# A change to a kernel

A Trainium2 kernel in raw Bass. Each change is traced through the code before it is run; then its result is given, and at the end why.

## The inputs

From the reference program:

~~~python
kernel_name = 'mk_macaron_d2_jaxref_r8_84f7f8'
~~~

The reference program's inputs, by name, type and shape:

~~~text
L0_attn_x: float32 [2, 1024, 128]
L0_attn_Wq: float32 [128, 128]
L0_attn_Wk: float32 [128, 128]
L0_attn_Wv: float32 [128, 128]
L0_attn_Wo: float32 [128, 128]
L0_attn_Wg: float32 [16, 128]
L0_attn_bg: float32 [16]
L0_ffn_Wr: float32 [128, 8]
L0_ffn_br: float32 [8]
L0_ffn_W1: float32 [8, 128, 128]
L0_ffn_b1: float32 [8, 128]
L0_ffn_W2: float32 [8, 128, 128]
L0_ffn_b2: float32 [8, 128]
L1_attn_Wq: float32 [128, 128]
L1_attn_bq: float32 [128]
L1_attn_Wk: float32 [128, 128]
L1_attn_bk: float32 [128]
L1_attn_Wv: float32 [128, 128]
L1_attn_bv: float32 [128]
L1_attn_gamma: float32 [128]
L1_attn_beta: float32 [128]
L1_ffn_Wr: float32 [128, 8]
L1_ffn_W1: float32 [8, 128, 512]
L1_ffn_b1: float32 [8, 512]
L1_ffn_W2: float32 [8, 512, 128]
L1_ffn_b2: float32 [8, 128]
~~~

## The kernel

This version passes the check below. Parts that the changes do not touch are left out, as marked.

~~~python
from contextlib import ExitStack
import concourse.bass as bass
from concourse import mybir
ALU = mybir.AluOpType
ACT = mybir.ActivationFunctionType
AX = mybir.AxisListType
F32 = mybir.dt.float32
BF16 = mybir.dt.bfloat16
U32 = mybir.dt.uint32
I32 = mybir.dt.int32
P = 128
B, S = 2, 1024
N = B * S
T = N // P
TB = S // P
E = 8
CAP = N // E
F1 = 512
FB = F1 // P
NT = T + E - 1
H, DH = 16, 8
EPS = 1e-5
QSCALE = DH ** -0.5
BIG = 65536.0
# ... lines 25 to 27 left out
NG = H // 4
GR = B * NG
# ... lines 30 to 37 left out
LEAD = 2
VD = 1
VG = 3
AEND = 12
# ... lines 42 to 54 stand in the diff
        ("a1_wq", P), ("a1_wk", P), ("a1_wv", P), ("a1_bv", P), ("a1_gamma", P), ("a1_beta", P),
    ):
        COLS[name] = (at, width)
        at += width
    return at
# ... lines 60 to 65 stand in the diff
def units_of(group):
    return [(4 * group + g, h) for h in range(2) for g in range(4)]
def tiles_of_unit(h):
    return range(HQ * h, HQ * (h + 1))
def attention_turns():
    turns, last = [], None
    for hh, h in [x for G in range(GR) for x in units_of(G)]:
        for n, i in enumerate(tiles_of_unit(h)):
# ... lines 74 to 80 left out
def attention_plan():
    turns = attention_turns()
    plan, at, held = [], 0, []
# ... lines 84 to 86 left out
    ahead = turns.index(("M", 3, 0)) + 1 + LEAD
    rest = len(turns) - ahead
    while at < ahead:
        plan.append(turns[at])
# ... lines 91 to 115 left out
def macaron_kernel(nc, x_in, params, f1_pack, f1_b2, out):
    with ExitStack() as ctx:
        def sb(name, shape, dt=F32):
            return ctx.enter_context(nc.sbuf_tensor(name, shape, dt))
        def sem(name):
            return ctx.enter_context(nc.semaphore(name))
        X = sb("X", [P, T, P])
        XN = sb("XN", [P, T, P + 1])
        XNT = sb("XNT", [P, N])
        C = sb("C", [P, NCOL])
        TRI = sb("TRI", [P, P], BF16)
        ONES = sb("ONES", [P, P], BF16)
# ... lines 128 to 135 left out
        LG = sb("LG", [P, T, E])
        LMAX = sb("LMAX", [P, T])
        EX = sb("EX", [P, T, E])
        SUM = sb("SUM", [P, T])
        GATE = sb("GATE", [P, T])
        HIT = sb("HIT", [P, T * E])
        NTH = sb("NTH", [P, T * E])
        MASK = sb("MASK", [P, E, T])
        MASKB = sb("MASKB", [P, E * T], BF16)
        INCL = sb("INCL", [P, E * T])
        POS = sb("POS", [P, E * T])
        PRD = sb("PRD", [P, E, T])
        SLOT = sb("SLOT", [P, T])
        PLACE = sb("PLACE", [P, T])
        KEPT = sb("KEPT", [P, T])
        SCAT = sb("SCAT", [P, T])
# ... lines 152 to 162 stand in the diff
        ARENA = sb("ARENA", [P, 32768])
        class Carve:
            def __init__(self):
                self.at = 0
            def __call__(self, *shape):
# ... lines 168 to 170 left out
                a = ARENA[:, self.at:self.at + size]
                self.at += size
                assert self.at <= 32768
                return a
            def bf(self, size):
                a = ARENA[:, self.at:self.at + size // 2].bitcast(BF16)
                self.at += size // 2
                assert self.at <= 32768
# ... lines 179 to 182 left out
        XG = m(T * P).rearrange("p (t d) -> p t d", t=T)
        YG = m(T * P).rearrange("p (t d) -> p t d", t=T)
        XS = m(NT * (P + 1)).rearrange("p (t d) -> p t d", t=NT)
        XST = m(NT * P)
        EO = m(NT * P).rearrange("p (t d) -> p t d", t=NT)
# ... lines 188 to 205 left out
        MD = m(NPT * P).rearrange("p (r n) -> p r n", r=NPT)
        ZT = m(2 * S).rearrange("p (r n) -> p r n", r=2)
        m.at = max(m.at, SPLIT + 7 * 512 + 2 * 3 * N // 2)
# ... lines 209 to 224 left out
        PS = ctx.enter_context(nc.psum_tensor("PS", [P, 8, 512], F32))
        sx = [nc.dram_tensor("slots_x", [T * P, P], F32, kind="Internal").ap()] * 2
        sx += [nc.dram_tensor(f"slots_x{k}", [NT * P, P + 1], F32, kind="Internal").ap() for k in (2, 3)]
# ... lines 228 to 231 left out
        def col(name, k=None, n=None):
            at, width = COLS[name]
            if k is None:
                return C[:, at:at + width]
            return C[:, at + k:at + k + n]
# ... lines 237 to 247 left out
        dve_step = sem("dve_step")
# ... lines 249 to 257 left out
        xt_copied = sem("xt_copied")
        logits_done = sem("logits_done")
        lg_ready = sem("lg_ready")
        ex_ready = sem("ex_ready")
        mask_ready = sem("mask_ready")
        counts_done = sem("counts_done")
        index_ready = sem("index_ready")
        gath_ready = sem("gath_ready")
        owner_ready = sem("owner_ready")
        xg_ready = sem("xg_ready")
        scattered = sem("scattered")
# ... lines 269 to 320 left out
        z_scaled = sem("z_scaled")
# ... lines 322 to 378 left out
        def _(sp):
            for a in range(0, T, 4):
                sp.dma_start(X[:, a:a + 4, :], x_rows[:, a:a + 4, :]).then_inc(x_loaded[a // 4], 16)
# ... lines 382 to 393 left out
            def moe(kind, k):
                sp.wait_ge(scattered, 16 * T * (k + 1))
                for c, (a, b) in enumerate(chunks_of(kind)):
                    width = P if kind == "ffn0" else P + 1
                    sp.dma_start(XS[:, a:b, 0:width], sx_rows[k][:, a:b, :]).then_inc(xs_loaded[c], 16)
                if kind == "ffn0":
                    for e in range(E):
                        sp.wait_ge(eo_copied, before(k, E, NT) + e + 1)
                        sp.dma_start(sy_rows[:, 2 * e:2 * e + 2, :], EO[:, 2 * e:2 * e + 2, :]).then_inc(eo_stored, 16)
                    return
                sp.wait_ge(y_scattered, 16 * NT * (k - 1))
                for c in range(T // 4):
                    sp.dma_start(YG[:, 4 * c:4 * c + 4, :], ty_rows[:, 4 * c:4 * c + 4, :]).then_inc(y_loaded[c], 16)
            def soft():
# ... lines 408 to 437 left out
                for r in range(3):
                    sp.dma_start(K3[MR + r:MR + r + 1, :, :, :].rearrange("o r g n -> o (r g n)"),
                                 ONES[0:Q3R * 4 * S // P, :]).then_inc(ones_loaded, 16)
# ... lines 441 to 447 left out
                for x in plan:
# ... lines 449 to 455 left out
                    if x[0] == "V" and x[1] % NS == NS - 1:
                        G = x[1] // NS
                        if G + Q3R < GR:
# ... lines 459 to 461 left out
            for kind, ln, k in STAGES:
                if kind in ("ffn0", "ffn1"):
                    moe(kind, k)
                elif kind == "lin":
# ... lines 466 to 468 left out
            for t in range(0, T, 4):
                sp.wait_ge(x_updated, T * 3 + t + 4)
                sp.dma_start(out_rows[:, t:t + 4, :], X[:, t:t + 4, :]).then_inc(out_stored, 16)
            sp.wait_ge(out_stored, 16 * T // 4)
# ... lines 473 to 479 stand in the diff
                    for t in range(4 * c, 4 * c + 4):
                        i = nc.tensor.matmul(PS[:, 2, t * E:(t + 1) * E], XNT[:, t * P:(t + 1) * P], wr,
                                             start=True, stop=True)
                    return i
                def gates(c):
                    pe.wait_ge(rest_loaded, 16)
# ... lines 486 to 516 stand in the diff
                    a, b = chunks[c]
                    pe.wait_ge(xs_loaded[c], 16 * (k + 1 if c < 4 else k - 1))
                    if c >= 2:
                        pe.wait_ge(xs_copied, nb + c - 1)
                    for t in range(a, b):
                        i = nc.tensor.transpose(PS[:, c % 2, (t - a) * P:(t - a + 1) * P], XS[:, t, 0:P], ident)
                    i.then_inc(xs_turned, 1)
                base = before(k, E, NT)
                if kind == "ffn0":
                    pe.wait_ge(ffn0_loaded, 16)
                    w1, w2 = col("f0_w1"), col("f0_w2")
                    def up(e):
# ... lines 529 to 531 left out
                        nc.tensor.matmul(PS[:, 4 + e % 2, 0:CAP], w1[:, e * P:(e + 1) * P],
                                         XST[:, e * CAP:(e + 1) * CAP], start=True, stop=True).then_inc(hid_done, 1)
# ... lines 534 to 553 left out
                pe.wait_ge(owner_ready, k - 1)
# ... lines 555 to 586 left out
            def linear(ln):
                pe.wait_ge(xt_copied, 4 * ln + 4)
# ... lines 589 to 649 left out
            def soft(ln):
                pe.wait_ge(xt_copied, 4 * ln + 4)
# ... lines 652 to 664 left out
                def wait_slot(n):
# ... lines 666 to 670 left out
                    else:
                        pe.wait_ge(z_scaled, 2 * k + i + 1)
# ... lines 673 to 684 left out
                for x in plan:
# ... lines 686 to 703 left out
                    elif kind == "M":
                        pe.wait_ge(m_split, maxima_number[k, i] + 1)
                        at, width = unit_columns(i)
                        o = PS[0:width, bank, 0:P // 2].bitcast(BF16)
                        nc.tensor.transpose(o, M3[:, k % 4, at:at + width], IDB[:, :]).then_inc(m_turned, 1)
                    elif kind == "T":
                        pe.wait_ge(z_copied, 4 * (k + 1))
                        for c in range(8 * i, 8 * i + 8):
                            src = ZT[:, :, :].rearrange("p a (r c) -> p c a r", c=16)[:, c]
# ... lines 713 to 726 left out
                    elif kind == "V":
# ... lines 728 to 734 left out
                        if diag is None:
# ... lines 736 to 741 left out
                        for lo, hi, what in parts:
                            if what == "masked":
                                pe.wait_ge(b_masked, masked_before(k + 1))
                            for g in range(4):
                                b, h = head_number(4 * G + g)
                                r = (4 * k + g) % NPT
                                v, width = V9[:, b * TB + j, h, :], 9
                                probs = PT[:, r, lo:hi]
                                if what == "denominator":
                                    v, width = ONE8, 32
                                elif what == "masked":
                                    v, width, probs = v[:, 0:DH], DH, MD[:, r, :]
                                ins = nc.tensor.matmul(PS[32 * g:32 * g + width, 7, lo:hi], v, probs,
                                                       start=(what == "denominator" and st in (0, TB)),
                                                       stop=(j == TB - 1), skip_group_check=True)
                        ins.then_inc(pv_done, 1)
# ... lines 758 to 764 stand in the diff
                    linear(ln)
                else:
                    soft(ln)
        @block.scalar
        def _(act):
# ... lines 770 to 782 left out
            def norm_turned(ln, after_soft):
                ahead = ln in (0, 2, 4)
                if ahead:
                    std(0)
                for c in range(T // 4):
                    if ahead and c + 1 < T // 4:
                        std(c + 1)
                    if ln == 2 and c == 0:
                        copy_y(1)
                    if after_soft and c == T // 4 - 1:
                        std(c)
                    if not ahead and (not after_soft or c == T // 4 - 1):
                        std(c)
# ... lines 796 to 803 stand in the diff
                    a, b = chunks[c]
                    act.wait_ge(xs_turned, nb + c + 1)
                    nc.scalar.copy(XST[:, a * P:b * P], PS[:, c % 2, 0:(b - a) * P]).then_inc(xs_copied, 1)
                copy_turned(0)
                copy_turned(1)
                base = before(k, E, NT)
                if kind == "ffn0":
                    for e in range(E):
# ... lines 812 to 816 left out
                        nc.scalar.activation(HG[:, e % 2, 0:CAP], PS[:, 4 + e % 2, 0:CAP], ACT.Relu,
                                             bias=col("f0_b1", e, 1)).then_inc(hid_active, 1)
                    return
                act.wait_ge(w_loaded, 16 * (E + 1))
                act.wait_ge(owner_ready, k - 1)
                def copy_w1(i):
                    owner = act.value_load(OWNERI[0:1, i:i + 1], min_val=0, max_val=E - 1)
                    if i >= 2:
                        act.wait_ge(hid_done, base + i - 1)
                    nc.scalar.copy(W1[:, i % 2, :], WT[:, bass.ds(owner * WB, F1)]).then_inc(w1_copied, 1)
                copy_w1(0)
                for i in range(NT):
# ... lines 829 to 832 left out
                    act.wait_ge(hid_biased, (k - 2) * NT + i + 1)
# ... lines 834 to 836 left out
            def linear():
                for c in range(4):
                    act.wait_ge(g_done, c + 1)
                    nc.scalar.activation(GT[:, c * 512:(c + 1) * 512], PS[:, 4 + c, :], ACT.Sigmoid,
                                         bias=col("a0_bg")).then_inc(g_ready, 1)
                for n in range(8):
# ... lines 843 to 852 left out
                    nc.scalar.activation(power, PS[:, bank, :], ACT.Exp, scale=scale).then_inc(exq_done, 1)
                copy_y(0)
            def soft():
                act.wait_ge(v9_ones, 1)
                nc.scalar.activation(BQS[:, :], col("a1_bq"), ACT.Copy, scale=S ** -0.5).then_inc(act_step, 1)
                act.wait_ge(act_step, 1)
                for n in range(8):
# ... lines 860 to 864 left out
                    nc.scalar.activation(QF[:, n % 4, :], PS[:, n % 4, :], ACT.Identity,
                                         bias=(BQS[:, :], col("a1_bk"))[w], scale=(S ** -0.5, 1.0)[w]).then_inc(qf_done, 1)
                    act.wait_ge(qf_done, n + 1)
                    nc.scalar.copy(PART[:, w, 0, four], QF[:, n % 4, :]).then_inc(part0_done, 1)
                for x in plan:
                    kind, k, i = x
                    if kind == "M":
# ... lines 872 to 875 left out
                        width = unit_columns(i)[1]
# ... lines 877 to 907 left out
        def _(dve):
            steps = [0]
            def link(ins):
                steps[0] += 1
                ins.then_inc(dve_step, 1)
                dve.wait_ge(dve_step, steps[0])
            stds = 0
            def stats(src, t):
                return nc.vector.bn_stats(STATS[:, t, :], src[:, t, :])
            def aggregated(c, last_stats):
                link(last_stats)
# ... lines 919 to 926 left out
            def inverse(c, number):
                dve.wait_ge(std_ready, number)
                r = RSTD[:, 4 * c:4 * c + 4]
                link(nc.vector.reciprocal(r, r))
            def norm(c, last_stats):
                inverse(c, variances(c, last_stats))
            def write_xn(c):
# ... lines 934 to 940 stand in the diff
                    for c in range(T // 4):
                        this = number
                        if c + 1 < T // 4:
                            number = variances(c + 1, before_norm(c + 1))
                        inverse(c, this)
                        write_xn(c)
                    return
# ... lines 948 to 953 stand in the diff
                nc.vector.tensor_copy(IDB[:, :], col("ident")).then_inc(consts_made, 1)
                nc.vector.memset(ONES[:, :], 1.0).then_inc(consts_made, 1)
                ids = col("ids")
                nc.vector.tensor_copy(FILL[:, P:P + 1].bitcast(U32), ids[:, T:T + 1]).then_inc(fill_made, 1)
                nc.vector.tensor_copy(XN[:, :, P:P + 1].rearrange("p t o -> p (t o)").bitcast(U32), ids[:, 0:T]
                                      ).then_inc(ids_made, 1)
            def after_load(c):
# ... lines 961 to 963 left out
                for t in range(4 * c, 4 * c + 4):
                    last = stats(X, t)
                return last
            def add_expert(k, t):
# ... lines 968 to 971 left out
                nc.vector.scalar_tensor_tensor(out=X[:, t, :], in0=YG[:, t, :], scalar=EFF[:, t:t + 1],
                                               in1=X[:, t, :], op0=ALU.mult, op1=ALU.add).then_inc(x_updated, 1)
# ... lines 974 to 1006 left out
            def after_soft(c):
                dve.wait_ge(z_scaled, GR)
# ... lines 1009 to 1012 left out
                return stats_of(X, c)
            def whole_chunks(piece):
                if piece == 0:
                    dve.wait_ge(z_scaled, GR // 2)
                if piece == 16:
                    dve.wait_ge(z_scaled, 3 * GR // 4)
# ... lines 1019 to 1026 left out
                elif 5 <= piece < 13 or 19 <= piece < 23:
                    c, part = divmod(piece - 5, 4) if piece < 13 else (2, piece - 19)
                    if part == 0:
                        scaled(c)
                    elif part == 1:
                        dve.wait_ge(first_roots, 1 if piece < 13 else 3)
                        attention_added(c)
                    elif part == 2:
                        aggregated(c, stats_of(X, c)).then_inc(first_vars, 1)
# ... lines 1036 to 1110 stand in the diff
                    dve.wait_ge(ffn0_loaded, 16)
                    for e in range(E):
                        dve.wait_ge(eo_done, base + e + 1)
                        nc.vector.tensor_tensor(
                            EO[:, 2 * e:2 * e + 2, :],
                            PS[:, 6 + e % 2, 0:2 * P].rearrange("p (s d) -> p s d", s=2),
                            col("f0_b2", e * P, P).unsqueeze(1).to_broadcast([P, 2, P]), ALU.add
                        ).then_inc(eo_copied, 1)
                else:
                    dve.wait_ge(w_loaded, 16 * (E + 1))
                    dve.wait_ge(owner_ready, k - 1)
                    owner = {}
                    def biased(i):
                        owner[i] = dve.value_load(OWNERI[0:1, i:i + 1], min_val=0, max_val=E - 1)
# ... lines 1125 to 1127 left out
                        b1 = WT[:, bass.ds(owner[i] * WB + F1 + FB * P, FB)].unsqueeze(2).to_broadcast([P, FB, P])
                        nc.vector.tensor_tensor(HB[:, i % 2, :].rearrange("p (f n) -> p f n", f=FB),
                                                PS[:, 4 + i % 2, :].rearrange("p (f n) -> p f n", f=FB), b1,
                                                ALU.add).then_inc(hid_biased, 1)
                    biased(0)
                    for i in range(NT):
                        if i + 1 < NT:
                            biased(i + 1)
                        dve.wait_ge(eo_done, base + i + 1)
                        nc.vector.tensor_tensor(EO[:, i, :], PS[:, 6 + i % 2, 0:P], B2[:, bass.ds(owner[i] * P, P)],
                                                ALU.add).then_inc(eo_copied, 1)
            def linear():
# ... lines 1140 to 1151 left out
                for n in range(B * DH):
# ... lines 1153 to 1162 left out
                    if n + 1 < B * DH:
                        nc.vector.tensor_tensor_scan(ST[:, n % 2, :], GT[:, b * S:(b + 1) * S], in_bank(n), 0.0,
                                                     ALU.mult, ALU.add).then_inc(state_done, 1)
                n, low, high = B * DH - 1, slice(0, 512), slice(512, S)
                gate, state = GT[:, S:2 * S], ST[:, n % 2, :]
                nc.vector.tensor_tensor_scan(state[:, low], gate[:, low], in_bank(n)[:, low], 0.0,
                                             ALU.mult, ALU.add).then_inc(state_done, 1)
                dve.wait_ge(state_done, n + 1)
                nc.vector.tensor_tensor_scan(state[:, high], gate[:, high], in_bank(n)[:, high], state[:, 511:512],
                                             ALU.mult, ALU.add).then_inc(state_done, 1)
# ... lines 1173 to 1175 left out
            def soft():
# ... lines 1177 to 1185 left out
                for c in range(4):
                    dve.wait_ge(vproj_done, c + 1)
                    nc.vector.tensor_tensor(
# ... lines 1189 to 1191 left out
                        ALU.add).then_inc(v9_ready, 1)
                z_steps = 0
                for x in plan:
                    kind, k, i = x
                    if kind == "A":
# ... lines 1197 to 1200 left out
                        nc.vector.tensor_reduce(NM[:, k % 4, i:i + 1],
                                                PS[:, slot:slot + 2, :].rearrange("p b n -> p (b n)"),
                                                AX.X, ALU.max, negate=True).then_inc(a_max, 1)
                    elif kind == "Z":
                        whole_chunks(k)
                    elif kind == "T":
# ... lines 1207 to 1211 left out
                        if 2 * k + i >= 1:
                            dve.wait_ge(z_scaled, 2 * k + i)
                        link(nc.vector.reciprocal(RD[:, :, :], ps[:, :, :, 8]))
                        nc.vector.tensor_tensor(zz, ps[:, :, :, 0:DH],
                                                RD[:, :, :].unsqueeze(3).to_broadcast([P, 8, 4, DH]),
# ... lines 1217 to 1223 stand in the diff
                        return after_moe(k, c)
                elif kind == "lin":
                    linear()
                    before_norm = after_linear
                else:
                    soft()
                    before_norm = after_soft
            for t in range(T):
                add_expert(3, t)
# ... lines 1233 to 1248 stand in the diff
                        pool.indirect_dma_start(ty, bass.IndirectOffsetOnAxis(ap=XS[:, i, P:P + 1].bitcast(U32), axis=0),
# ... lines 1250 to 1256 stand in the diff
                                            bass.IndirectOffsetOnAxis(ap=GATHI[:, t:t + 1], axis=0),
                                            bounds_check=slots - 1, oob_is_err=False).then_inc(gathered[t], 16)
            def linear():
                for n in range(B * DH):
# ... lines 1261 to 1266 left out
                    nc.gpsimd.tensor_tensor(QS[:, n % 8, 0:w], QT[:, b * S:b * S + w], ST[:, n % 2, 0:w], ALU.mult
                                            ).then_inc(qs_done, 1)
            def soft():
# ... lines 1270 to 1289 left out
                for c in range(T // 4):
                    four = X[:, 4 * c:4 * c + 4, :]
                    beta = col("a1_beta").unsqueeze(1).to_broadcast([P, 4, P])
                    nc.gpsimd.tensor_tensor(four, four, beta, ALU.add).then_inc(beta_added, 1)
                def inverse_roots(low, high, count):
                    pool.wait_ge(first_vars, count)
# ... lines 1296 to 1306 left out
                for x in plan:
# ... lines 1308 to 1310 left out
                    if kind == "S":
# ... lines 1312 to 1321 left out
                        nc.gpsimd.tensor_tensor(m2, rest, m1, ALU.subtract).then_inc(m_split, 1)
# ... lines 1323 to 1334 left out
            for kind, ln, k in STAGES:
                if kind in ("ffn0", "ffn1"):
                    moe(kind, k)
                elif kind == "lin":
# ... lines 1339 to 1341 left out
def kernel(**inputs):
    import numpy as np
    import concourse.bacc as _bacc
    from concourse.bass_utils import run_bass_kernel_spmd as _run
    g = {k: np.asarray(v) for k, v in inputs.items()}
    x = np.ascontiguousarray(g["L0_attn_x"].reshape(N, P))
    f = np.float32
    def rows(v):
        return np.broadcast_to(v.reshape(1, -1), (P, v.size))
    k, q = np.arange(P)[:, None], np.arange(P)[None, :]
    w1, w2 = g["L1_ffn_W1"], g["L1_ffn_W2"]
    part = {
        "ident": (k == q).astype(f), "tri": -(k > q).astype(f),
# ... lines 1355 to 1361 stand in the diff
        "a1_bq": g["L1_attn_bq"][:, None], "a1_bk": g["L1_attn_bk"][:, None],
        "f0_w1": g["L0_ffn_W1"].transpose(1, 0, 2).reshape(P, E * P),
        "f0_w2": g["L0_ffn_W2"].transpose(1, 0, 2).reshape(P, E * P),
        "f0_b2": rows(g["L0_ffn_b2"]),
        "a0_wq": g["L0_attn_Wq"].T, "a0_wk": g["L0_attn_Wk"].T,
        "a0_wg": np.repeat(g["L0_attn_Wg"].T, DH, axis=1),
        "a0_wv": np.repeat(g["L0_attn_Wv"].T.reshape(P, H, DH).transpose(0, 2, 1)[..., None], DH, axis=3).reshape(P, DH * P),
        "a0_wo": g["L0_attn_Wo"].T.reshape(H, 2, 4, P).transpose(2, 1, 0, 3).reshape(P, P),
        "hsum": (np.arange(32)[None, None, :] == 16 * np.arange(2)[None, :, None] + np.arange(P)[:, None, None] // DH
                 ).astype(f).reshape(P, 64),
        "a1_wq": g["L1_attn_Wq"].T, "a1_wk": g["L1_attn_Wk"].T, "a1_wv": g["L1_attn_Wv"].T,
        "a1_bv": rows(g["L1_attn_bv"]), "a1_gamma": rows(g["L1_attn_gamma"]), "a1_beta": rows(g["L1_attn_beta"]),
    }
    for name, (_, width) in COLS.items():
        assert part[name].shape == (P, width), (name, part[name].shape)
    params = np.ascontiguousarray(np.concatenate([part[name] for name in COLS], axis=1))
    pack = np.ascontiguousarray(np.concatenate([
        w1, w2.reshape(E, FB, P, P).transpose(0, 2, 1, 3).reshape(E, P, FB * P),
        g["L1_ffn_b1"].reshape(E, FB, P).transpose(0, 2, 1)], axis=2))
    b2 = np.ascontiguousarray(rows(g["L1_ffn_b2"]))
# ... lines 1382 to 1388 left out
~~~

## The check

Each version is built for the chip and then run in the instruction-level simulator with its race detector on. The run must end, and the outputs must be finite and agree with the reference within bounds. A version can fail by a data race, a semaphore race, a deadlock, NaN or inf, wrong values, a read of memory that it has not written, or a refusal by the build. The simulator fills memory that was never written with NaN and refuses most reads of bytes that still belong to an earlier tile. The race detector takes semaphore waits and drains, with what follows from them, as order. Queue order serves between TensorE's matmuls and transposes, except in the row-tile case below; on another engine it does not order a compute instruction's write after an earlier compute instruction's read, whatever the distance. It also counts as data races, when nothing orders them, two engines on one PSUM bank and 32-partition quadrant, reads included; two matmuls from different row tiles of one tiling mode into one bank and quadrant; and two Pool instructions in which different Q7 cores both read or both write the same 16 partitions, the cores being counted from each operand's start partition. A wait on an engine's compute instruction covers its earlier compute instructions. Most reads of SBUF or PSUM bytes last written under another tensor's name are refused, padding included.

## Change 1, to the kernel above

~~~diff
--- before.py
+++ after.py
@@ -42,13 +42,15 @@
 STEPS = [(0, j) for j in range(TB)] + [(1, j) for j in range(TB)]
 NS = len(STEPS)
 Z0 = 3
+HALVES = ((0, T // 2), (T // 2, T))
+PARTS = (HALVES, HALVES, HALVES, ((0, T),))
 ZSTEPS = [GR // 2 * NS + Z0 + n for n in range(16)] + [3 * GR // 4 * NS + Z0 + n for n in range(9)]
 ROOTS = {4: (0, 8, 2), 13: (0, 8, 4), 18: (8, 12, 5), 23: (8, 12, 6)}
 COLS = {}
 def _columns():
     at = 0
     for name, width in (
-        ("ident", P), ("tri", P), ("r8", P), ("r16", P), ("e256", P), ("jt", P), ("ti", NT * E), ("ids", T + 1),
+        ("ident", P), ("tri", P), ("r8", P), ("r16", P), ("e256", P), ("jt", P), ("ti", NT * 2 * E), ("ids", T + 1),
         ("f0_wr", E), ("f0_br", E), ("f0_b1", E), ("f1_wr", E), ("a0_bg", 1), ("a1_bq", 1), ("a1_bk", 1),
         ("f0_w1", E * P), ("f0_w2", E * P), ("f0_b2", E * P),
         ("a0_wq", P), ("a0_wk", P), ("a0_wg", P), ("a0_wv", DH * P), ("a0_wo", P), ("hsum", 2 * 32),
@@ -60,6 +62,8 @@
 NCOL = _columns()
 EARLY = COLS["f0_w1"][0]
 FFN0 = COLS["a0_wq"][0]
+def part_number(k, p):
+    return sum(len(x) for x in PARTS[:k]) + p + 1
 def head_of(group, g):
     u, ab = (group % NG) // 2, group % 2
     return 8 * u + 2 * g + ab
@@ -152,11 +156,18 @@
         GATH = sb("GATH", [P, T])
         EFF = sb("EFF", [P, T])
         CMP = sb("CMP", [P, E, T])
+        COUNT = sb("COUNT", [P, E])
         TILES = sb("TILES", [P, E])
-        ENDS = sb("ENDS", [P, E])
+        TILES2 = sb("TILES2", [P, E])
+        FRESH = sb("FRESH", [P, E])
+        ENDS = sb("ENDS", [P, 2 * E])
         BASE = sb("BASE", [P, E])
-        CMP2 = sb("CMP2", [P, NT, E])
+        SKIP = sb("SKIP", [P, E])
+        FULL = sb("FULL", [P, E])
+        FROM = sb("FROM", [P, E])
+        CMP2 = sb("CMP2", [P, NT, 2 * E])
         OWNER = sb("OWNER", [P, NT])
+        OVER = sb("OVER", [P, NT])
         OWNERI = sb("OWNERI", [P, NT], I32)
         SCATI = sb("SCATI", [P, T], U32)
         GATHI = sb("GATHI", [P, T], U32)
@@ -473,7 +484,7 @@
         @block.tensor
         def _(pe):
             ident = col("ident")
-            def norm_turned(ln, kind):
+            def norm_turned(ln, kind, k):
                 wr = col("f0_wr" if kind == "ffn0" else "f1_wr")
                 def logits(c):
                     pe.wait_ge(xt_copied, 4 * ln + c + 1)
@@ -486,31 +497,56 @@
                     pe.wait_ge(xt_copied, 4 * ln + c + 1)
                     nc.tensor.matmul(PS[:, 4 + c, :], col("a0_wg"), XNT[:, c * 512:(c + 1) * 512],
                                      start=True, stop=True).then_inc(g_done, 1)
-                if ln == 5:
-                    pe.wait_ge(z_scaled, GR)
-                for c in range(T // 4):
+                def turn(c):
                     pe.wait_ge(xn_ready, T * ln + 4 * c + 4)
                     if 4 * ln + c >= 2:
                         pe.wait_ge(xt_copied, 4 * ln + c - 1)
                     for t in range(4 * c, 4 * c + 4):
                         i = nc.tensor.transpose(PS[:, c % 2, (t % 4) * P:(t % 4 + 1) * P], XN[:, t, 0:P], ident)
                     i.then_inc(xt_turned, 1)
-                    if kind in ("ffn0", "ffn1") and c >= 1 and (ln < 5 or c == 1):
-                        logits(c - 1)
-                    if ln == 5 and c == T // 4 - 2:
-                        logits(c - 1)
-                        logits(c)
-                    if kind == "lin" and c >= 1:
-                        gates(c - 1)
-                if kind == "lin":
-                    gates(T // 4 - 1)
-                if kind in ("ffn0", "ffn1"):
-                    logits(T // 4 - 1).then_inc(logits_done, 1)
+                if ln == 5:
+                    pe.wait_ge(z_scaled, GR)
+                    turn(0)
+                    turn(1)
+                    logits(0)
+                    turn(2)
+                    logits(1)
+                    logits(2)
+                    turn(3)
+                    logits(3).then_inc(logits_done, 1)
+                    counts(k, 0)
+                elif kind in ("ffn0", "ffn1"):
+                    turn(0)
+                    turn(1)
+                    logits(0)
+                    logits(1).then_inc(logits_done, 1)
+                    turn(2)
+                    if kind == "ffn0":
+                        turn(3)
+                        logits(2)
+                        counts(k, 0)
+                    else:
+                        counts(k, 0)
+                        turn(3)
+                        logits(2)
+                    logits(3).then_inc(logits_done, 1)
+                    counts(k, 1)
+                else:
+                    for c in range(T // 4):
+                        turn(c)
+                        if kind == "lin" and c >= 1:
+                            gates(c - 1)
+                    if kind == "lin":
+                        gates(T // 4 - 1)
+            def counts(k, p):
+                a, b = PARTS[k][p]
+                mask = MASKB[:, a * E:b * E]
+                at, width = 2 * a * E, (b - a) * E
+                pe.wait_ge(mask_ready, part_number(k, p))
+                nc.tensor.matmul(PS[:, 3, at:at + width], TRI[:, :], mask, start=True, stop=True)
+                nc.tensor.matmul(PS[:, 3, at + width:at + 2 * width], ONES[:, :], mask, start=True,
+                                 stop=True).then_inc(counts_done, 1)
             def moe(kind, ln, k):
-                pe.wait_ge(mask_ready, k + 1)
-                nc.tensor.matmul(PS[:, 3, 0:P], TRI[:, :], MASKB[:, :], start=True, stop=True)
-                nc.tensor.matmul(PS[:, 3, P:2 * P], ONES[:, :], MASKB[:, :], start=True,
-                                 stop=True).then_inc(counts_done, 1)
                 chunks = chunks_of(kind)
                 nb = before(k, len(chunks_of("ffn0")), len(chunks_of("ffn1")))
                 def turn(c):
@@ -758,7 +794,7 @@
             pe.wait_ge(early_loaded, 16)
             pe.wait_ge(consts_made, 3)
             for kind, ln, k in STAGES:
-                norm_turned(ln, kind)
+                norm_turned(ln, kind, k)
                 if kind in ("ffn0", "ffn1"):
                     moe(kind, ln, k)
                 elif kind == "lin":
@@ -796,8 +832,13 @@
                     act.wait_ge(xt_turned, 4 * ln + c + 1)
                     nc.scalar.copy(XNT[:, c * 512:(c + 1) * 512], PS[:, c % 2, :]).then_inc(xt_copied, 1)
             def moe(kind, k):
-                act.wait_ge(lg_ready, k + 1)
-                nc.scalar.activation(EX[:, :, :], LG[:, :, :], ACT.Exp).then_inc(ex_ready, 1)
+                if kind == "ffn0":
+                    for p, (a, b) in enumerate(PARTS[k]):
+                        act.wait_ge(lg_ready, part_number(k, p))
+                        nc.scalar.activation(EX[:, a:b, :], LG[:, a:b, :], ACT.Exp).then_inc(ex_ready, 1)
+                else:
+                    act.wait_ge(lg_ready, part_number(k, len(PARTS[k]) - 1))
+                    nc.scalar.activation(EX[:, :, :], LG[:, :, :], ACT.Exp).then_inc(ex_ready, 1)
                 chunks = chunks_of(kind)
                 nb = before(k, len(chunks_of("ffn0")), len(chunks_of("ffn1")))
                 def copy_turned(c):
@@ -934,7 +975,7 @@
                 for t in range(4 * c, 4 * c + 4):
                     nc.vector.tensor_scalar(XN[:, t, 0:P], X[:, t, :], MV[:, t, 0:1], RSTD[:, t:t + 1],
                                             ALU.subtract, ALU.mult).then_inc(xn_ready, 1)
-            def normed(before_norm, ahead):
+            def normed(before_norm, ahead, between=None):
                 first = T // 4 - 1 if before_norm == after_soft else 0
                 if ahead:
                     number = variances(0, before_norm(0))
@@ -948,6 +989,8 @@
                 for c in range(first, T // 4):
                     norm(c, before_norm(c))
                     write_xn(c)
+                    if c == 2 and between is not None:
+                        between()
             def constants():
                 dve.wait_ge(early_loaded, 16)
                 nc.vector.tensor_copy(TRI[:, :], col("tri")).then_inc(consts_made, 1)
@@ -1036,75 +1079,136 @@
                 else:
                     dve.wait_ge(first_roots, 2 if piece < 16 else 4)
                     write_xn(piece - 14 if piece < 16 else 2)
-            def over_e(a):
-                return a.rearrange("p (t e) -> p e t", e=E)
+            def chosen(k, p):
+                a, b = PARTS[k][p]
+                n, flat = b - a, slice(a * E, b * E)
+                dve.wait_ge(logits_done, part_number(k, p))
+                logits = PS[:, 2, flat].rearrange("p (t e) -> p t e", e=E)
+                lg = LG[:, a:b, :]
+                if k < 2:
+                    br = col("f0_br").unsqueeze(1).to_broadcast([P, n, E])
+                    link(nc.vector.tensor_tensor(lg, logits, br, ALU.add))
+                else:
+                    link(nc.vector.tensor_copy(lg, logits))
+                link(nc.vector.tensor_reduce(LMAX[:, a:b], lg, AX.X, ALU.max))
+                nc.vector.tensor_tensor(lg, lg, LMAX[:, a:b].unsqueeze(2).to_broadcast([P, n, E]),
+                                        ALU.subtract).then_inc(lg_ready, 1)
+                dve.wait_ge(lg_ready, part_number(k, p))
+                link(nc.vector.tensor_scalar(HIT[:, flat], lg.rearrange("p t e -> p (t e)"), -(2.0 ** -25), None,
+                                             ALU.is_ge))
+                link(nc.vector.tensor_tensor_scan(NTH[:, flat], col("r8", 0, n * E), HIT[:, flat], 0.0,
+                                                  ALU.mult, ALU.add))
+                over_e = "p (t e) -> p e t"
+                link(nc.vector.scalar_tensor_tensor(out=MASK[:, :, a:b], in0=NTH[:, flat].rearrange(over_e, e=E),
+                                                    scalar=1.0, in1=HIT[:, flat].rearrange(over_e, e=E),
+                                                    op0=ALU.is_equal, op1=ALU.mult))
+                nc.vector.tensor_copy(MASKB[:, flat].rearrange("p (e t) -> p e t", e=E), MASK[:, :, a:b]
+                                      ).then_inc(mask_ready, 1)
+            def gated(k, p):
+                a, b = (0, T) if k >= 2 else PARTS[k][p]
+                dve.wait_ge(ex_ready, 2 * k + p + 1 if k < 2 else k + 3)
+                link(nc.vector.tensor_reduce(SUM[:, a:b], EX[:, a:b, :], AX.X, ALU.add))
+                link(nc.vector.reciprocal(GATE[:, a:b], SUM[:, a:b]))
+            def ranked(k, p):
+                a, b = PARTS[k][p]
+                n, flat = b - a, slice(a * E, b * E)
+                dve.wait_ge(counts_done, part_number(k, p))
+                at, width = 2 * a * E, n * E
+                behind, total = PS[:, 3, at:at + width], PS[:, 3, at + width:at + 2 * width]
+                restart = col("r8" if n == 8 else "r16", 0, width)
+                link(nc.vector.tensor_tensor_scan(INCL[:, flat], restart, total, 0.0, ALU.mult, ALU.add))
+                link(nc.vector.tensor_tensor(POS[:, flat], INCL[:, flat], behind, ALU.add))
+                by_e = "p (e t) -> p e t"
+                return POS[:, flat].rearrange(by_e, e=E), INCL[:, flat].rearrange(by_e, e=E)[:, :, n - 1:n]
+            def spread(a, n):
+                return a.unsqueeze(2).to_broadcast([P, E, n])
+            def slots0(k, p):
+                a, b = PARTS[k][p]
+                part, n = slice(a, b), b - a
+                by_t = PRD[:, :, part].rearrange("p e t -> p t e")
+                chosen(k, p)
+                gated(k, p)
+                link(nc.vector.tensor_tensor(PRD[:, :, part], col("e256").rearrange("p (e t) -> p e t", e=E)[:, :, part],
+                                             MASK[:, :, part], ALU.mult))
+                link(nc.vector.tensor_reduce(SLOT[:, part], by_t, AX.X, ALU.add))
+                pos, count = ranked(k, p)
+                if p == 0:
+                    link(nc.vector.tensor_copy(COUNT[:, :].unsqueeze(2), count))
+                else:
+                    link(nc.vector.tensor_tensor(pos, pos, spread(COUNT[:, :], n), ALU.add))
+                link(nc.vector.tensor_tensor(PRD[:, :, part], pos, MASK[:, :, part], ALU.mult))
+                link(nc.vector.tensor_reduce(PLACE[:, part], by_t, AX.X, ALU.add))
+                link(nc.vector.tensor_scalar(KEPT[:, part], PLACE[:, part], float(CAP), None, ALU.is_lt))
+                link(nc.vector.tensor_tensor(SLOT[:, part], SLOT[:, part], PLACE[:, part], ALU.add))
+                link(nc.vector.scalar_tensor_tensor(out=SCAT[:, part], in0=KEPT[:, part], scalar=-BIG,
+                                                    in1=SLOT[:, part], op0=ALU.mult, op1=ALU.add))
+                link(nc.vector.tensor_scalar(SCAT[:, part], SCAT[:, part], BIG, None, ALU.add))
+                nc.vector.tensor_copy(SCATI[:, part], SCAT[:, part]).then_inc(index_ready, 1)
+                for t in range(a, b):
+                    nc.vector.tensor_scalar(XG[:, t, :], XN[:, t, 0:P], GATE[:, t:t + 1], None,
+                                            ALU.mult).then_inc(xg_ready, 1)
+                link(nc.vector.tensor_tensor(GATH[:, part], SLOT[:, part], KEPT[:, part], ALU.mult))
+                nc.vector.tensor_copy(GATHI[:, part], GATH[:, part]).then_inc(gath_ready, 1)
+                link(nc.vector.scalar_tensor_tensor(out=EFF[:, part], in0=GATE[:, part], scalar=0.5,
+                                                    in1=KEPT[:, part], op0=ALU.mult, op1=ALU.mult))
+            def tiles_needed(out, ends):
+                link(nc.vector.tensor_tensor(CMP[:, :, :], ends.to_broadcast([P, E, T]),
+                                             col("jt").rearrange("p (e t) -> p e t", e=E), ALU.is_gt))
+                link(nc.vector.tensor_reduce(out, CMP[:, :, :], AX.X, ALU.add))
+            def slots1(k, p):
+                a, b = PARTS[k][p]
+                part, n = slice(a, b), b - a
+                slots = PRD[:, :, part]
+                chosen(k, p)
+                pos, count = ranked(k, p)
+                if p == 0:
+                    tiles_needed(TILES[:, :], count)
+                    link(nc.vector.tensor_tensor_scan(ENDS[:, 0:E], col("r16", 1, E), TILES[:, :], 0.0,
+                                                      ALU.mult, ALU.add))
+                    link(nc.vector.tensor_tensor(BASE[:, :], ENDS[:, 0:E], TILES[:, :], ALU.subtract))
+                    link(nc.vector.tensor_scalar(SKIP[:, :], BASE[:, :], float(P), -1.0, ALU.mult, ALU.add))
+                    link(nc.vector.tensor_tensor(slots, pos, spread(SKIP[:, :], n), ALU.add))
+                else:
+                    link(nc.vector.tensor_tensor(COUNT[:, :].unsqueeze(2), COUNT[:, :].unsqueeze(2), count, ALU.add))
+                    tiles_needed(TILES2[:, :], COUNT[:, :].unsqueeze(2))
+                    link(nc.vector.tensor_tensor(FRESH[:, :], TILES2[:, :], TILES[:, :], ALU.subtract))
+                    link(nc.vector.tensor_tensor_scan(ENDS[:, E:2 * E], col("r16", 1, E), FRESH[:, :], ENDS[:, E - 1:E],
+                                                      ALU.mult, ALU.add))
+                    link(nc.vector.tensor_tensor(SKIP[:, :], ENDS[:, E:2 * E], TILES2[:, :], ALU.subtract))
+                    link(nc.vector.tensor_tensor(SKIP[:, :], SKIP[:, :], BASE[:, :], ALU.subtract))
+                    link(nc.vector.tensor_scalar(SKIP[:, :], SKIP[:, :], float(P), None, ALU.mult))
+                    link(nc.vector.tensor_tensor(pos, pos, spread(FULL[:, :], n), ALU.subtract))
+                    link(nc.vector.scalar_tensor_tensor(out=slots, in0=pos, scalar=0.0, in1=spread(SKIP[:, :], n),
+                                                        op0=ALU.is_gt, op1=ALU.mult))
+                    link(nc.vector.tensor_tensor(pos, pos, spread(FROM[:, :], n), ALU.add))
+                    link(nc.vector.tensor_tensor(slots, slots, pos, ALU.add))
+                link(nc.vector.tensor_tensor(slots, slots, MASK[:, :, part], ALU.mult))
+                link(nc.vector.tensor_reduce(SLOT[:, part], slots.rearrange("p e t -> p t e"), AX.X, ALU.add))
+                nc.vector.tensor_copy(SCATI[:, part], SLOT[:, part]).then_inc(index_ready, 1)
+                if b < T:
+                    link(nc.vector.tensor_copy(COUNT[:, :].unsqueeze(2), count))
+                    link(nc.vector.scalar_tensor_tensor(out=FULL[:, :], in0=TILES[:, :], scalar=float(P),
+                                                        in1=COUNT[:, :], op0=ALU.mult, op1=ALU.subtract))
+                    link(nc.vector.tensor_scalar(FROM[:, :], ENDS[:, 0:E], float(P), -1.0, ALU.mult, ALU.add))
+            def owners(k):
+                m = E * len(PARTS[k])
+                cmp = CMP2[:, :, 0:m]
+                link(nc.vector.tensor_tensor(cmp, col("ti").rearrange("p (i e) -> p i e", e=2 * E)[:, :, 0:m],
+                                             ENDS[:, 0:m].unsqueeze(1).to_broadcast([P, NT, m]), ALU.is_ge))
+                link(nc.vector.tensor_reduce(OWNER[:, :], cmp, AX.X, ALU.add))
+                if len(PARTS[k]) == 2:
+                    link(nc.vector.tensor_scalar(OVER[:, :], OWNER[:, :], float(E), -float(E), ALU.is_ge, ALU.mult))
+                    link(nc.vector.tensor_tensor(OWNER[:, :], OWNER[:, :], OVER[:, :], ALU.add))
+                nc.vector.tensor_scalar(OWNERI[:, :], OWNER[:, :], float(E - 1), None, ALU.min
+                                        ).then_inc(owner_ready, 1)
             def moe(kind, k):
-                dve.wait_ge(logits_done, k + 1)
-                logits = PS[:, 2, 0:T * E].rearrange("p (t e) -> p t e", e=E)
                 if kind == "ffn0":
-                    br = col("f0_br").unsqueeze(1).to_broadcast([P, T, E])
-                    link(nc.vector.tensor_tensor(LG[:, :, :], logits, br, ALU.add))
+                    for p in range(len(PARTS[k])):
+                        slots0(k, p)
                 else:
-                    link(nc.vector.tensor_copy(LG[:, :, :], logits))
-                link(nc.vector.tensor_reduce(LMAX[:, :], LG[:, :, :], AX.X, ALU.max))
-                nc.vector.tensor_tensor(LG[:, :, :], LG[:, :, :], LMAX[:, :].unsqueeze(2).to_broadcast([P, T, E]),
-                                        ALU.subtract).then_inc(lg_ready, 1)
-                dve.wait_ge(lg_ready, k + 1)
-                link(nc.vector.tensor_scalar(HIT[:, :], LG[:, :, :].rearrange("p t e -> p (t e)"), -(2.0 ** -25), None,
-                                             ALU.is_ge))
-                link(nc.vector.tensor_tensor_scan(NTH[:, :], col("r8"), HIT[:, :], 0.0, ALU.mult, ALU.add))
-                link(nc.vector.scalar_tensor_tensor(out=MASK[:, :, :], in0=over_e(NTH[:, :]), scalar=1.0,
-                                                    in1=over_e(HIT[:, :]), op0=ALU.is_equal, op1=ALU.mult))
-                nc.vector.tensor_copy(MASKB[:, :], MASK[:, :, :].rearrange("p e t -> p (e t)")
-                                      ).then_inc(mask_ready, 1)
-                dve.wait_ge(ex_ready, k + 1)
-                link(nc.vector.tensor_reduce(SUM[:, :], EX[:, :, :], AX.X, ALU.add))
-                link(nc.vector.reciprocal(GATE[:, :], SUM[:, :]))
-                by_t = PRD[:, :, :].rearrange("p e t -> p t e")
-                if kind == "ffn0":
-                    link(nc.vector.tensor_tensor(PRD[:, :, :], col("e256").rearrange("p (e t) -> p e t", e=E),
-                                                 MASK[:, :, :], ALU.mult))
-                    link(nc.vector.tensor_reduce(SLOT[:, :], by_t, AX.X, ALU.add))
-                dve.wait_ge(counts_done, k + 1)
-                behind, total = PS[:, 3, 0:P], PS[:, 3, P:2 * P]
-                link(nc.vector.tensor_tensor_scan(INCL[:, :], col("r16"), total, 0.0, ALU.mult, ALU.add))
-                link(nc.vector.tensor_tensor(POS[:, :], INCL[:, :], behind, ALU.add))
-                pos = POS[:, :].rearrange("p (e t) -> p e t", e=E)
-                if kind == "ffn0":
-                    link(nc.vector.tensor_tensor(PRD[:, :, :], pos, MASK[:, :, :], ALU.mult))
-                    link(nc.vector.tensor_reduce(PLACE[:, :], by_t, AX.X, ALU.add))
-                    link(nc.vector.tensor_scalar(KEPT[:, :], PLACE[:, :], float(CAP), None, ALU.is_lt))
-                    link(nc.vector.tensor_tensor(SLOT[:, :], SLOT[:, :], PLACE[:, :], ALU.add))
-                    link(nc.vector.scalar_tensor_tensor(out=SCAT[:, :], in0=KEPT[:, :], scalar=-BIG, in1=SLOT[:, :],
-                                                        op0=ALU.mult, op1=ALU.add))
-                    link(nc.vector.tensor_scalar(SCAT[:, :], SCAT[:, :], BIG, None, ALU.add))
-                    nc.vector.tensor_copy(SCATI[:, :], SCAT[:, :]).then_inc(index_ready, 1)
-                    for t in range(T):
-                        nc.vector.tensor_scalar(XG[:, t, :], XN[:, t, 0:P], GATE[:, t:t + 1], None,
-                                                ALU.mult).then_inc(xg_ready, 1)
-                    link(nc.vector.tensor_tensor(GATH[:, :], SLOT[:, :], KEPT[:, :], ALU.mult))
-                    nc.vector.tensor_copy(GATHI[:, :], GATH[:, :]).then_inc(gath_ready, 1)
-                    link(nc.vector.scalar_tensor_tensor(out=EFF[:, :], in0=GATE[:, :], scalar=0.5, in1=KEPT[:, :],
-                                                        op0=ALU.mult, op1=ALU.mult))
-                else:
-                    ends = INCL[:, :].rearrange("p (e t) -> p e t", e=E)[:, :, T - 1:T].to_broadcast([P, E, T])
-                    link(nc.vector.tensor_tensor(CMP[:, :, :], ends, col("jt").rearrange("p (e t) -> p e t", e=E),
-                                                 ALU.is_gt))
-                    link(nc.vector.tensor_reduce(TILES[:, :], CMP[:, :, :], AX.X, ALU.add))
-                    link(nc.vector.tensor_tensor_scan(ENDS[:, :], col("r16", 1, E), TILES[:, :], 0.0,
-                                                      ALU.mult, ALU.add))
-                    link(nc.vector.tensor_tensor(BASE[:, :], ENDS[:, :], TILES[:, :], ALU.subtract))
-                    link(nc.vector.tensor_scalar(BASE[:, :], BASE[:, :], float(P), -1.0, ALU.mult, ALU.add))
-                    link(nc.vector.tensor_tensor(PRD[:, :, :], pos, BASE[:, :].unsqueeze(2).to_broadcast([P, E, T]),
-                                                 ALU.add))
-                    link(nc.vector.tensor_tensor(PRD[:, :, :], PRD[:, :, :], MASK[:, :, :], ALU.mult))
-                    link(nc.vector.tensor_reduce(SLOT[:, :], by_t, AX.X, ALU.add))
-                    nc.vector.tensor_copy(SCATI[:, :], SLOT[:, :]).then_inc(index_ready, 1)
-                    link(nc.vector.tensor_tensor(CMP2[:, :, :], col("ti").rearrange("p (i e) -> p i e", e=E),
-                                                 ENDS[:, :].unsqueeze(1).to_broadcast([P, NT, E]), ALU.is_ge))
-                    link(nc.vector.tensor_reduce(OWNER[:, :], CMP2[:, :, :], AX.X, ALU.add))
-                    nc.vector.tensor_scalar(OWNERI[:, :], OWNER[:, :], float(E - 1), None, ALU.min
-                                            ).then_inc(owner_ready, 1)
+                    slots1(k, len(PARTS[k]) - 1)
+                    owners(k)
+                    gated(k, 0)
                     link(nc.vector.tensor_scalar(EFF[:, :], GATE[:, :], 0.5, None, ALU.mult))
                 base = before(k, E, NT)
                 if kind == "ffn0":
@@ -1217,7 +1321,7 @@
                                                 ALU.mult).then_inc(z_scaled, 1)
             before_norm = after_load
             for kind, ln, k in STAGES:
-                normed(before_norm, ln in (0, 2, 4))
+                normed(before_norm, ln in (0, 2, 4), lambda: slots1(k, 0) if ln == 3 else None)
                 if kind in ("ffn0", "ffn1"):
                     moe(kind, k)
                     def before_norm(c, k=k):
@@ -1233,16 +1337,17 @@
         @block.gpsimd
         def _(pool):
             def moe(kind, k):
-                pool.wait_ge(index_ready, k + 1)
                 src = XG if kind == "ffn0" else XN
                 slots = tiles_of(kind) * P
                 pool.wait_ge(slots_filled[k if k > 1 else 0], 16)
-                for t in range(T):
-                    if kind == "ffn0":
-                        pool.wait_ge(xg_ready, T * k + t + 1)
-                    pool.indirect_dma_start(sx[k], bass.IndirectOffsetOnAxis(ap=SCATI[:, t:t + 1], axis=0),
-                                            src[:, t, :], None, bounds_check=slots - 1, oob_is_err=False
-                                            ).then_inc(scattered, 16)
+                for p, (a, b) in enumerate(PARTS[k]):
+                    pool.wait_ge(index_ready, part_number(k, p))
+                    for t in range(a, b):
+                        if kind == "ffn0":
+                            pool.wait_ge(xg_ready, T * k + t + 1)
+                        pool.indirect_dma_start(sx[k], bass.IndirectOffsetOnAxis(ap=SCATI[:, t:t + 1], axis=0),
+                                                src[:, t, :], None, bounds_check=slots - 1, oob_is_err=False
+                                                ).then_inc(scattered, 16)
                 if kind == "ffn1":
                     for i in range(NT):
                         pool.wait_ge(eo_copied, before(k, E, NT) + i + 1)
@@ -1250,7 +1355,7 @@
                                                 EO[:, i, :], None, bounds_check=N - 1, oob_is_err=False
                                                 ).then_inc(y_scattered, 16)
                     return
-                pool.wait_ge(gath_ready, k + 1)
+                pool.wait_ge(gath_ready, 2 * k + 2)
                 pool.wait_ge(eo_stored, 16 * before(k + 1, E, NT))
                 for t in range(T):
                     pool.indirect_dma_start(YG[:, t, :], None, sy[0:slots, :],
@@ -1355,7 +1460,7 @@
         "r8": rows((np.arange(P) % E != 0).astype(f)), "r16": rows((np.arange(P) % T != 0).astype(f)),
         "e256": rows((np.arange(P) // T * CAP).astype(f)), "jt": rows((np.arange(P) % T * P).astype(f)),
         "ids": np.concatenate([P * q[:, :T] + k, np.full((P, 1), BIG)], axis=1).astype(f),
-        "ti": rows((np.arange(NT * E) // E).astype(f)),
+        "ti": rows((np.arange(NT * 2 * E) // (2 * E)).astype(f)),
         "f0_wr": g["L0_ffn_Wr"], "f0_br": rows(g["L0_ffn_br"]), "f0_b1": g["L0_ffn_b1"].T,
         "f1_wr": g["L1_ffn_Wr"],
         "a0_bg": np.repeat(g["L0_attn_bg"], DH)[:, None],
~~~

### Trace

1. The hunks, in order.
- `PARTS` is added: halves (0,8),(8,16) for k=0,1,2 and (0,16) for k=3.
- `ti` widens from 184 to 368 columns.
- `part_number` gives 1,2 | 3,4 | 5,6 | 7.
- New SBUF tensors: COUNT, TILES2, FRESH, SKIP, FULL, FROM, OVER. ENDS and CMP2 double.
- PE: `norm_turned` is reordered, `logits_done` rises per part, and `counts` (bank 3) moves into it.
- PE driver passes k.
- ACT: Exp runs per half for ffn0 and whole for ffn1.
- DVE: `normed` gains `between` after c == 2.
- DVE: routing is split into `chosen`, `gated`, `ranked`, `slots0`, `slots1`, `owners`.
- DVE driver: `slots1(k, 0)` runs inside ln == 3.
- Pool: the scatter waits `index_ready` per part.
- Pool: `gath_ready` waits 2k+2.
- Host: `ti` is rebuilt.

2. Stage numbers. STAGES is left out. `x_updated, T * 3`, `slots_x{k}` for (2,3) and `owner_ready, k - 1` fit ln 0 ffn0 k=0, ln 1 lin, ln 2 ffn0 k=1, ln 3 ffn1 k=2, ln 4 soft, ln 5 ffn1 k=3.

3. Semaphore totals. `logits_done`, `lg_ready`, `mask_ready`, `counts_done` and `index_ready` rise 2,2,2,1, matching `part_number`. `ex_ready` rises 2,2,1,1; `gated` waits 1,2,3,4, then k+3 = 5 and 6. `gath_ready` reaches 2 and 4, which is 2k+2. All agree.

4. Bank 2 at ln 0. PE order: turn0, turn1, logits0, logits1 (`logits_done`=1), turn2, turn3, logits2, counts(0,0), logits3 (=2), counts(0,1). `chosen(0,0)` reads `PS[:, 2, 0:64]` on all 128 partitions; `logits(2)` writes columns 64:96 of the same bank. The Trainium skill, "PSUM — Partial Sum Buffer", states that two engines in one bank and quadrant collide even on disjoint columns. Is the DVE read ordered against `logits(2)`?
- The read waits `logits_done >= 1`, which covers PE up to logits1 only.
- `logits(2)` waits `xt_copied >= 3`, from ACT's copy after turn2.
- DVE calls `slots0` from `moe`, after `normed` has issued all of `write_xn(3)`. The read therefore comes after `xn_ready` = 16 is issued, not before it.
- turn3 waits `xn_ready >= 16`, which covers DVE up to `write_xn(3)` and nothing later.
- ACT's printed waits before `xt_copied` are `xt_turned` and those of `std`, whose body is left out. All `std` calls serve `variances`, which precede `write_xn(3)` on DVE; `std` waiting for DVE work after `write_xn(3)` has no support in the printed lines.

So `logits(2)` has no edge from the DVE read. In the other direction, `logits_done >= 1` was raised before `logits(2)` was issued, and the DVE's other waits (`std_ready`) come from ACT at `std(3)`. With `ahead`, `std(3)` is issued at c=2, before the copy of chunk 2 that `logits(2)` needs, so it cannot carry `logits(2)`. The two accesses are unordered both ways: a PE write and a DVE read on bank 2, same quadrants. The timing also overlaps: both follow `write_xn(3)` closely. The old code had one `logits_done` after the last logits, which closed this. The fault stands, and it repeats at ln 2.

5. `logits(3)` at ln 0. It follows `counts(0,0)`, whose `pe.wait_ge(mask_ready, 1)` covers the DVE read of bank 2. This pair is ordered, which shows that `logits(2)` alone sits on the wrong side of that wait.

6. Bank 3 at ln 0. counts(0,0) writes columns 0:64 and 64:128; counts(0,1) has at=128 and writes 128:256. `ranked(0,0)` reads 0:128 after `counts_done >= 1`. counts(0,1) waits `mask_ready >= 2`, raised in `chosen(0,1)`, which DVE runs after all of `slots0(0,0)` with its linked reads. Ordered. Each matmul has `start=True` and nothing accumulates, so cleared written-bits leave the data intact.

7. ln 3 (k=2). PE: turn0, turn1, logits0, logits1, turn2, counts(2,0), turn3, logits2, logits3, counts(2,1). DVE: `write_xn(2)`, `slots1(2,0)`, norm(3), `write_xn(3)`.
- Bank 2: `mask_ready >= 5` precedes logits2, so the read is ordered here.
- Deadlock? `logits_done`=5 needs `xt_copied` 14, hence `xn_ready` for chunks 0 and 1, already raised. counts(2,0) needs turn2, whose `xn_ready` comes from `write_xn(2)`. ACT, not ahead, runs std(0), copy0, std(1), copy1, std(2), copy2, std(3); std(3) needs variances(3), which follows `slots1`, and `slots1` needs only copy1. No cycle forms.
- At ln 0 counts(0,0) waits behind logits2, needing copy2 only; ACT reaches Exp after copy3, which needs turn3, already issued. That also runs through.

8. Reuse across stages. `chosen(2,0)` writes LG[0:8] after `gated(1,1)` waited `ex_ready >= 4`. ACT's whole Exp for k=2 waits `lg_ready >= 6`. `slots1(2,0)` writes SCATI[0:8] during ln 3: Pool's k=1 scatters must have completed. They lead through `scattered`, `xs_loaded`, `eo_done` to DVE's `moe(1)`, which precedes it. GATHI and EFF are not written by `slots1`. The scatter for part 0 of k=2 reads XN[0:8], covered by `index_ready >= 5`, raised after `write_xn(1)`. Clear.

9. First reads. COUNT is written at p=0 before p=1 in both paths. FULL and FROM are written when b < T. For k=3, m=8, only ENDS[0:8] and `CMP2[:, :, 0:8]` are read, freshly written. `count` points into INCL, written by `ranked`. SBUF growth is about 1.7 KB per partition; the total cannot be formed from the printed lines.

10. Values for ffn0. MASKB holds e-major blocks per half; with n=8 the `r8` pattern restarts every 8 columns, once per expert. Adding COUNT of the first half restores the global rank. The `e256` slice [:, :, part] still gives e·256.

11. Values for ffn1. Part 0: slot = pos + BASE·128 − 1. Part 1: pos' = pos − FULL.
- For pos' ≤ 0: slot = pos − TILES·128 + COUNT + ENDS·128 − 1 = pos + COUNT + BASE·128 − 1, filling the last tile.
- For pos' > 0: SKIP·128 is added, with SKIP = ENDS2 − TILES2 − BASE = ENDS2 − FRESH − ENDS. The slot is pos' − 1 + (ENDS2 − FRESH)·128, the fresh tile.
- Total tiles are the sum of TILES2, at most 23 = NT.
- OWNER counts ends ≤ i over 16 entries; in the second region it is 8+e and OVER subtracts 8. Unused tiles give 16−8=8, clamped to 7.
The arithmetic holds.

12. Operands. The scan's initial value `ENDS[:, E - 1:E]` is a [P,1] SBUF pointer, disjoint from the output E:2E. Each DVE instruction takes at most one PSUM tensor input (`total`, `behind`, `logits`). All operands start at partition 0. Nothing printed is illegal.

13. Weighing. Counts, values and first reads close, and no wait cycle appears. The open fault is step 4: `logits(2)` writes bank 2 while `chosen(0,0)` reads bank 2, with no wait joining them in either direction. It arises in the first stage and does not depend on data. The forecast is a data race, a PSUM bank conflict at ln 0.

Verdict before the run: it fails with a data race (chance of passing: 10 in 100).

### Result

The version failed with a data race.

~~~text
PsumBankConflict: PSUM bank conflict (core 0): PE WRITE(PS) and the earlier DVE READ(PS) both use PSUM bank 2, partitions 0-31, and nothing orders them: the earlier instruction is DVE instruction #58 and engine PE is only synchronized with DVE instructions through #57.
Prior Instruction I-9640 : DVE TensorTensor wait:S[logits_done]>=1 out=[dt.float32@LG_set:[[128, 128], [1, 64]]] in=[dt.float32@PS_set+1024:[[4096, 128], [1, 64]], dt.float32@C_set+1161:[[6628, 128], [0, 8], [1, 8]]] op=AluOpType.add  update:S[dve_step]++1
Current Instruction I-410 :  PE Matmult wait:S[xt_copied]>=3 out=[dt.float32@PS_set+1088:[[4096, 128], [1, 8]]] in=[dt.float32@C_set+1153:[[6628, 128], [1, 8]], dt.float32@XNT_set+1024:[[2048, 128], [1, 128]]] start_tensor_calc=True stop_tensor_calc=True tile_size=(128, 128) tile_position=(0, 0) 
~~~

## Trying a fix

Step 4 found this. DVE #58 is `chosen(0,0)`'s bias add on bank 2, columns 0:64; PE's I-410 is `logits(2)`'s first matmul, t = 8, at byte 1088 - 1024 = 64, column 16 if offsets count elements in four bytes, else column 64; it waits only `xt_copied` >= 3.

~~~diff
--- before.py
+++ after.py
@@ -524,6 +524,6 @@
                     if kind == "ffn0":
                         turn(3)
+                        counts(k, 0)
                         logits(2)
-                        counts(k, 0)
                     else:
                         counts(k, 0)
~~~

`counts(k, 0)` waits `mask_ready` 1 or 3, which follows the DVE's bank 2 read, so `logits(2)` is now ordered at ln 0 and ln 2. That mask needs only `logits(1)` and `write_xn(3)`, both served by PE work already issued, `turn(3)` included, so no cycle appears. Bank 3 keeps its waits. What remains is a later fault that the early stop hid, in the ln 3 overlap or the part arithmetic. Chance of passing: 86 in 100.

The patched version passed the check.

The pass confirms in the simulator that `mask_ready` orders `logits(2)` after the bank 2 read; ln 2 was not tested alone, and the patched version was not run on a chip. The run showed no later fault of the kind that the try expected. It cures the fault but gives up overlap of `logits(2)` with mask making. A `mask_ready` wait directly before `logits(2)` would also do. The "byte 1088 - 1024 = 64, column 16" given before the patch is false: 64 counts four-byte elements, hence column 64.

## Why change 1 failed

The deciding rule is in the Trainium skill, "PSUM — Partial Sum Buffer": two engines may not touch one bank and quadrant unordered, even on disjoint columns. In the original kernel the single `logits_done` followed the last logits, so every logits write of the stage to bank 2 preceded the read.

By that page, a chip is harmed whenever the two overlap in time: `PSUM_COLLISION`, status 1004, and mostly wrong data for the reader (not run).

The trace in hindsight. Step 4 decided it, and its pair is the one in the message.

Step 2 inferred STAGES from constants, and steps 4 and 7 rested on the left-out body of `std`. The message settles step 4's doubt about that body. "Both follow `write_xn(3)` closely" was a guess about timing. The repeat at ln 2 was not shown by the failing run, which stopped in the first stage; the patch applies the same order there.

Step 5 holds too, and it named the wait that the patch uses. In step 7's last bullet `counts(0,0)` waits behind `logits(2)`, an order that the patch reverses, so the pass does not test it. The `ffn1` branch is unchanged, so step 7's order on bank 2 was tested as printed.

To carry over. When a stage is split into parts so that a reader of PSUM starts after the first part, check that every other matmul of the stage into the same bank and 32-partition quadrant is ordered before or after that read; disjoint columns do not separate them.
